# A change to a kernel

A Trainium2 kernel in raw Bass. Each change is traced through the code before it is run; then its result is given, and at the end why.

## The inputs

From the reference program:

~~~python
kernel_name = 'mk_flamingo_gated_d2_seqx_r8_3b70f5'
~~~

The reference program's inputs, by name, type and shape:

~~~text
x: float32 [32, 128, 128]
ctx_1024: float32 [32, 128, 128]
g_xattn: float32 [2]
g_ffn: float32 [2]
L0_xattn_ifgate_w: float32 [16, 384]
L0_xattn_ifgate_b: float32 [16]
L0_xattn_outnorm_w: float32 [128]
L0_ffn_W1: float32 [512, 128]
L0_ffn_b1: float32 [512]
L0_ffn_W2: float32 [128, 512]
L0_ffn_b2: float32 [128]
L1_ffn_gate_weight: float32 [8, 128]
L1_ffn_w1: float32 [8, 512, 128]
L1_ffn_b1: float32 [8, 512]
L1_ffn_w2: float32 [8, 128, 512]
L1_ffn_b2: float32 [8, 128]
~~~

## The kernel

This version passes the check below. Parts that the changes do not touch are left out, as marked.

~~~python
import math
from contextlib import ExitStack
import concourse.bass as bass
import concourse.mybir as mybir
F32 = mybir.dt.float32
BF16 = mybir.dt.bfloat16
I16 = mybir.dt.int16
I32 = mybir.dt.int32
U32 = mybir.dt.uint32
ALU = mybir.AluOpType
ACT = mybir.ActivationFunctionType
AX = mybir.AxisListType.X
P = 128
B = 32
D = 128
NH, DH = 8, 16
HID = 512
NC = HID // P
E = 8
G4 = B // 4
TOK = B * P
KTH = 4 * 128 * 6
MAGIC = 12582912.0
BIG = 1e30
LN_EPS, NORM_EPS, BACKEND_EPS = 1e-5, 1e-6, 5e-5
GATE_CAP = 15.0
VW = DH + 1
HALF = P // 2
QC = P // 2
LAG = 4
EACH = 2
NSTEP = HALF + LAG
RTW = QC + 1
GROUPS = (NSTEP - LAG + EACH - 1) // EACH
PAIRS = NSTEP // 2
# ... lines 36 to 41 stand in the diff
SLACK = 0.41
LOG_A = 2.0 / (2.0 ** 23 * math.log2(RADIX))
LOG_B = 2.0 * (HALF - 0.5 + (0.043 - 127.0) / math.log2(RADIX))
XCUTS = [(512, 1024), (1024, 2048), (2048, 3072), (3072, 4096)]
SEARCH_AT = 48
SHIFT = [31] + [29 - 2 * n for n in range(15)] + [0]
ROUNDS = len(SHIFT)
COUNT_AT = {SEARCH_AT + 5 * n: n for n in range(ROUNDS)}
NS = 2
APPLIED = (1, 4, 5, 6, 7)
def program(nc, x, ctx_, g_x, g_f, if_w, if_b, on_w, a_w1, a_b1, a_w2, a_b2, gate_w, m_w1, m_b1, m_w2, m_b2, out):
    with ExitStack() as stack:
        def sb(name, shape, dt=F32):
            return stack.enter_context(nc.sbuf_tensor(name, shape, dt))
        def sem(name):
            return stack.enter_context(nc.semaphore(name))
        xs = sb("xs", [P, B, D])
        cs = sb("cs", [P, B, D])
        xn_w1 = sb("xn_w1", [P, B * D])
        kT_w2 = sb("kT_w2", [P, B * D])
        A = sb("A", [P, 16384])
        Bm = sb("Bm", [P, 14848])
        slab = sb("slab", [P, 2048])
        slab2 = sb("slab2", [P, 512])
        PS = stack.enter_context(nc.psum_tensor("PS", [P, 8, 512], F32))
        xn = xn_w1[:].rearrange("p (b d) -> p b d", b=B)
        kT = kT_w2
        qTm = A[:, 0:8192].rearrange("p (r c) -> p r c", r=2)
        bmask = A[:, 8192:9216].bitcast(BF16).rearrange("p (k h t) -> p k h t", k=4, h=4)
        av = A[:, 10240:12288].rearrange("p (w g t) -> p w g t", w=2, g=G4)
        av_res = A[:, 12288:14336].rearrange("p (w g t) -> p w g t", w=2, g=G4)
        av_late, res_late = (Bm[:, a:a + 1024].rearrange("p (w g t) -> p w g t", w=2, g=4) for a in (6656, 7680))
# ... lines 74 to 83 left out
        hid = A[:, 0:16384].rearrange("p (c t) -> p c t", c=NC)
# ... lines 85 to 87 left out
        hqi = Bm[:, 0:8192].bitcast(I16).rearrange("p (c t) -> p c t", c=NC)
        xqi = Bm[:, 8192:10240].bitcast(I16)
# ... lines 90 to 94 left out
        rooted = A[:, 12288:16384].rearrange("p (b j) -> p b j", b=B)
        rows_dram = nc.dram_tensor("rooted_rows", (HALF, 2, B, P), F32, kind="Internal").ap()
        dsq = Bm[:, 0:4096].rearrange("p (b j) -> p b j", b=B)
        dd = A[:, QC:QC + NSTEP * QC].rearrange("p (s j) -> p s j", j=QC)
        mins = A[:, 0:NSTEP * QC].rearrange("p (s j) -> p s j", j=QC)
        two_rows = lambda a: A[:, a:a + 2 * QC].bitcast(BF16).rearrange("p (k s j) -> p k s j", k=2, s=2)
# ... lines 101 to 108 left out
        kb = A[:, 8192:8192 + NSTEP * QC].bitcast(BF16).rearrange("p (s j) -> p s j", j=P)
# ... lines 110 to 117 left out
        w1h = xn_w1[:, 0:2048].bitcast(BF16).rearrange("p (e c t) -> p e c t", e=E, c=NC)
        w1l = xn_w1[:, 2048:4096].bitcast(BF16).rearrange("p (e c t) -> p e c t", e=E, c=NC)
# ... lines 120 to 127 left out
        pwh = sb("pwh", [P, QC], BF16)
# ... lines 129 to 162 left out
        qs = sb("qs", [P, 40])
# ... lines 164 to 166 left out
        wqb = xn_w1[:, 3584:4096].bitcast(BF16)
        w1q = slab2[:, 0:256].bitcast(BF16)
        w2q = slab2[:, 256:512].bitcast(BF16).rearrange("p (c d) -> p c d", c=NC)
        aa = sb("aa", [P, B])
        ee = sb("ee", [2 * B, HALF + 1])
        pathm = Bm[:, 4096:8192].rearrange("p (b j) -> p b j", b=B)
        hmm = sb("hmm", [P, 2, B])
        selw = A[:, 16000:16384].bitcast(BF16).rearrange("p (k n) -> p k n", k=3)
        eT = sb("eT", [P, 2, B])
        ec = sb("ec", [P, B])
        square = Bm[:, 6656:7680].bitcast(BF16).rearrange("p (b d) -> p b d", b=B // 2)
        cstat = Bm[:, 7680:7776].rearrange("p (b w) -> p b w", w=6)
        cmean = Bm[:, 7776:7808].rearrange("p (b w) -> p b w", w=2)
        wraw = slab[:, 0:2048].rearrange("p (s c) -> p s c", s=4)
        lg = A[:, 15360:15616].rearrange("p (b e) -> p b e", b=B)
        gts = A[:, 15616:15872].rearrange("p (b e) -> p b e", b=B)
        gparts = A[:, 0:384].bitcast(BF16).rearrange("p (g w) -> p g w", g=G4)
        gpT = A[0:96, 384:896].bitcast(BF16)
        b2parts = A[0:96, 896:1152].bitcast(BF16)
        sel = sb("sel", [P, 16])
        seli = sb("seli", [P, 16], U32)
        key, ones32, step = (seli[:, k:k + 1] for k in range(3))
        cand, digit, base = seli[:, 4:7], seli[:, 8:11], seli[:, 12:15]
        ykept = Bm[:, 0:NS * 4096]
        gbias = Bm[:, NS * 4096:(NS + 1) * 4096]
        S = {n: sem(n) for n in (
            "pool_step", "dve_step", "act_step",
            "consts_made", "mask_swapped", "small_in", "b2_in", "small_turned", "small_kept", "tg_ready",
            "csq_done", "aa_turned", "bn_done", "ln_sqrt", "ln_done", "shift_ready", "ln_half", "q_turned", "c_turned", "q_kept", "k_kept",
            "gates_summed", "gates_kept", "gates_turned", "gates_biased", "gates_capped", "nlf_ready", "cumsum_done", "a_ready", "a_turned",
            "m_ready", "m_turned", "m_tok_ready", "expnm_ready", "av_ready", "cut_done", "left_over", "part_ready", "mblk_ready", "vaug_ready",
            "out_cleared", "ld_ready", "sc_ready", "exp_done", "prod_done", "av_done", "ot_kept", "o_turned", "o_kept",
            "gain_ready", "norm_step", "onto_step", "osq_done", "osum_done", "root_step", "roots_ready", "weighted", "x2_ready",
# ... lines 200 to 206 stand in the diff
            "x4_scales", "x4_even", "x4_odd", "x4_turned", "x4_kept", "x4_split", "logits_done", "count_ready", "count_all", "late_added", "bias_added", "gb_kept",
            "b2_split", "gl_ready", "gt_turned", "gt_kept", "gb_done", "h_ready", "h_gelu", "h_low_pool", "h_low_dve", "y_ready",
            "y_added", "stored")}
        x_in = [sem(f"x_in{c}") for c in range(4)]
        ctx_in = [sem(f"ctx_in{c}") for c in range(4)]
        raw_in = [sem(f"raw_in{c}") for c in range(4)]
        rows_in = x_in + ctx_in[:1]
        def bank(n, a=0, b=512):
            return PS[:, n, a:b]
        def bankb(n):
            return PS[:, n, 0:256].bitcast(BF16)
        bias_bank_b = PS[:, 6, :].bitcast(BF16)
        def expansion_bank(g):
            return 2 + g if g in (2, 3) else 6 + g % 2
        def turned_bank(g):
            return 7 - g % 2 if g else 6
        def rows_of(j, left=False):
            if j:
                return res_late if left else av_late
            return (av_res if left else av)[:, :, 0:4]
        def flat(v, w):
            return v[:, w].rearrange("p g t -> p (g t)")
        def side(v, j):
            return v[:, :, 4 * j:4 * j + 4]
        def g4(ap, g):
            return ap[:, 4 * g:4 * g + 4]
        def four(ap):
            return ap.rearrange("p (k t) -> p k t", k=4)
        def rep(ap, n):
            return ap.unsqueeze(1).to_broadcast([ap.shape[0], n, ap.shape[1]])
        def kept(m):
            return oall[:, 4 * (m % 4):4 * (m % 4) + 4, :].rearrange("p b (s w) -> p (b s) w", s=2)
# ... lines 239 to 245 left out
            return ap.unsqueeze(2).to_broadcast([ap.shape[0], ap.shape[1], n])
        def raw_load(sp, n):
            if n >= 4:
                sp.wait_ge(S["raw_turned"], n - 3)
            if n < E:
                dst, src = four(wraw[:, n % 4, :]), m_w1[n].rearrange("(c p) d -> p c d", c=NC)
            else:
                dst, src = wraw[:, n % 4, :], m_w2[n - E]
            sp.dma_start(dst, src).then_inc(raw_in[n % 4], 16)
        def weights(n):
            return (w1h, w1l) if n < E else (w2h, w2l)
        block = stack.enter_context(nc.Block())
        @block.sync
        def _(sp):
            small = [(ifw_n, if_w), (ifb_b[:], if_b.partition_broadcast(P)),
                     (onw_b[:], on_w.partition_broadcast(P)),
                     (tgr[:, 0:2], g_x.partition_broadcast(P)), (tgr[:, 2:4], g_f.partition_broadcast(P)),
                     (ab1_n, a_b1.rearrange("(c p) -> c p", c=NC)), (ab2_b[:], a_b2.partition_broadcast(P)),
                     (gw_n, gate_w), (mb1_n, m_b1.rearrange("e (c p) -> (e c) p", c=NC))]
            for c in range(4):
                sp.dma_start(xs[:, 8 * c:8 * c + 8], x[8 * c:8 * c + 8].rearrange("b t d -> t b d")).then_inc(x_in[c], 16)
                sp.dma_start(cs[:, 8 * c:8 * c + 8], ctx_[8 * c:8 * c + 8].rearrange("b t d -> t b d")).then_inc(ctx_in[c], 16)
                if c == 0:
                    for dst, src in small:
                        sp.dma_start(dst, src).then_inc(S["small_in"], 16)
            sp.wait_ge(S["consts_made"], 1)
            for copy in range(3):
                for k in range(4):
                    r = 32 * copy + 8 * k
                    sp.dma_start(b2blk[r:r + 8, k, :], m_b2).then_inc(S["b2_in"], 16)
            sp.dma_start(w1n.rearrange("p (c d) -> p c d", c=NC), a_w1.rearrange("(c p) d -> p c d", c=NC)).then_inc(S["aw_in"], 16)
            sp.dma_start(w2n, a_w2).then_inc(S["aw_in"], 16)
            sp.wait_ge(S["ffn2_added"], 1)
# ... lines 279 to 290 stand in the diff
            for n in range(4, 2 * E):
                raw_load(sp, n)
            for k, blk in enumerate([*range(NS, 3 * NS), *range(NS)]):
                sp.wait_ge(S["bias_added"], k + 1)
                sp.dma_start(out[4 * blk:4 * blk + 4].rearrange("b t d -> t b d"), g4(xs, blk)).then_inc(S["stored"], 16)
            for blk in range(3 * NS, G4):
                sp.wait_ge(S["y_added"], blk * E + (E + 2))
                sp.dma_start(out[4 * blk:4 * blk + 4].rearrange("b t d -> t b d"), g4(xs, blk)).then_inc(S["stored"], 16)
            sp.wait_ge(S["stored"], 16 * G4)
        @block.gpsimd
        def _(pool):
            steps = [0]
            def link(ins):
                steps[0] += 1
                ins.then_inc(S["pool_step"], 1)
                pool.wait_ge(S["pool_step"], steps[0])
            pool.memset(identf[:], 0.0)
            pool.memset(identb[:], 0.0)
            pool.memset(tri[:], 1.0)
            pool.memset(neg[:], 0.0)
            pool.memset(ones[:], 1.0)
            pool.memset(pm[:, 13:14], -0.5)
            pool.iota(pidx[:, 0:1], [[0, 1]], base=0, channel_multiplier=1)
            pool.iota(hidx[:], [[1, 8]], base=0, channel_multiplier=0)
            pool.iota(iota2[:], [[2, P]], base=0, channel_multiplier=0, allow_small_or_imprecise_dtypes=True)
            link(pool.memset(b2blk[:], 0.0))
            line = [[1, P]]
            pool.affine_select(out=identf[:], in_=identf[:], compare_op=ALU.not_equal, fill=1.0, base=0, pattern=line, channel_multiplier=-1)
            pool.affine_select(out=identb[:], in_=identb[:], compare_op=ALU.not_equal, fill=1.0, base=0, pattern=line, channel_multiplier=-1)
            pool.affine_select(out=tri[:], in_=tri[:], compare_op=ALU.is_ge, fill=0.0, base=0, pattern=line, channel_multiplier=-1)
            pool.affine_select(out=neg[:], in_=neg[:], compare_op=ALU.is_ge, fill=-BIG, base=0, pattern=line, channel_multiplier=-1).then_inc(S["consts_made"], 1)
            pool.wait_ge(S["consts_made"], 1)
# ... lines 323 to 339 left out
                f = lambda k: fin[:, k, 32 * m:32 * m + 32]
                t = osq[:, m % 2]
                chain(pool.tensor_tensor(f(2), f(0), f(0), ALU.mult), m, 1)
                chain(pool.tensor_tensor(f(2), f(2), f(1), ALU.mult), m, 2)
                chain(pool.tensor_scalar(f(2), f(2), -0.5, 1.5, ALU.mult, ALU.add), m, 3)
                chain(pool.tensor_tensor(f(0), f(0), f(2), ALU.mult), m, 4)
                chain(pool.tensor_tensor(by_head(t), heads(m)[:, :, :, 0:DH], spread_out(f(0)), ALU.mult), m, 5)
                chain(pool.tensor_tensor(four(t), four(t), rep(onw_b[:], 4), ALU.mult), m, 6)
            def onto(m):
                pool.tensor_tensor(g4(xs, m), g4(xs, m), four(osq[:, m % 2]), ALU.add).then_inc(S["x2_ready"], 1)
            for m in range(G4 - 1):
                normed(m)
                onto(m)
            m = G4 - 1
            pool.wait_ge(S["x2_ready"], m)
            pool.wait_ge(S["o_kept"], B)
            for k in range(4):
                ins = pool.tensor_tensor(osq[:, (m + 1) % 2, P * k:P * k + P].rearrange("p (n j w) -> p n j w", n=2, j=4),
                                         heads(m)[:, 2 * k:2 * k + 2, :, 0:DH],
                                         onw_b[:].rearrange("p (n j w) -> p n j w", n=2, j=4), ALU.mult)
            ins.then_inc(S["weighted"], 1)
            pool.wait_ge(S["x2_ready"], G4)
            link(pool.tensor_copy(less, identf[:]))
            link(pool.memset(less[0:1, :], -1.0))
            pool.memset(less[0:1, 0:1], 0.0).then_inc(S["less_made"], 1)
            pool.memset(negm, 0.0)
            link(pool.memset(mirror, 0.0))
            line = [[1, HALF]]
            pool.affine_select(out=negm[:, 0:HALF], in_=negm[:, 0:HALF], compare_op=ALU.not_equal, fill=-1.0, base=HALF, pattern=line, channel_multiplier=-1)
            pool.affine_select(out=negm[:, HALF:P], in_=negm[:, HALF:P], compare_op=ALU.not_equal, fill=-1.0, base=1 - P, pattern=line, channel_multiplier=1)
            pool.affine_select(out=mirror[:, 0:HALF], in_=mirror[:, 0:HALF], compare_op=ALU.not_equal, fill=1.0, base=0, pattern=line, channel_multiplier=-1)
            pool.affine_select(out=mirror[:, HALF:P], in_=mirror[:, HALF:P], compare_op=ALU.not_equal, fill=1.0, base=1 - P, pattern=line, channel_multiplier=1).then_inc(S["mirror_made"], 1)
# ... lines 372 to 377 stand in the diff
            pool.wait_ge(S["ln_half"], 1)
            pool.tensor_tensor(xs[:], xs[:], rep(ab2_b[:], B), ALU.add).then_inc(S["b2_added"], 1)
            pool.wait_ge(S["hq_ready"], G4)
            link(pool.memset(dd[HALF:P, 0:LAG], 0.0))
            link(pool.memset(dd[0:HALF, HALF:NSTEP], 0.0))
            pool.wait_ge(S["ffn2_done"], G4)
            pool.memset(rt[:, 0, 1:RTW], BIG)
            link(pool.memset(rt[:, :, 0:1], BIG))
            pool.memset(rr[:, 0:1], BIG)
            pool.memset(rt[0:HALF, 0, 0:1], 0.0).then_inc(S["rt_ready"], 1)
            def split_x4(g):
                pool.wait_ge(S["x4_kept"], g + 2)
                w = slice(512 * g, 512 * g + 512)
                pool.tensor_tensor(x4l[:, w], x4f[:, g], x4h[:, w], ALU.subtract).then_inc(S["x4_split"], 1)
            def low(blk, e, c):
                pool.wait_ge(S["h_gelu"], blk * (E * NC) + (e * NC + c + 5))
# ... lines 394 to 400 stand in the diff
                    split_x4(e - 2)
            split_x4(G4 - 2)
            split_x4(G4 - 1)
            with pool.Fori(1, NS) as blk:
                for e in range(E):
                    for c in range(NC):
                        low(blk, e, c)
            for c in range(NC):
                low(NS, 0, c)
            b2f = b2blk[:].rearrange("p k d -> p (k d)")
            pool.wait_ge(S["b2_in"], 16 * 12)
            link(pool.tensor_copy(b2parts, b2f))
            pool.tensor_tensor(b2parts[64:96], b2f[64:96], b2parts[64:96], ALU.subtract).then_inc(S["b2_split"], 1)
        @block.scalar
        def _(act):
            steps = [0]
            def link(ins):
                steps[0] += 1
                ins.then_inc(S["act_step"], 1)
                act.wait_ge(S["act_step"], steps[0])
            def ln(n, halves=(0, 1)):
                for h in halves:
                    act.wait_ge(S["bn_done"], 2 * n + h + 1)
                    if n == 1 and h == 0:
                        w = slice(16 * h, 16 * h + 16)
                        link(act.activation(lnt[:, 5, w], lnt[:, 4, w], ACT.Ln, bias=cst[:, 0:1]))
                        act.activation(lnt[:, 7, w], lnt[:, 5, w], ACT.Exp, scale=-0.5).then_inc(S["ln_sqrt"], 1)
                        continue
                    act.activation(lnt[:, 5, 16 * h:16 * h + 16], lnt[:, 4, 16 * h:16 * h + 16], ACT.Sqrt, bias=cst[:, 0:1]).then_inc(S["ln_sqrt"], 1)
            act.sem_inc(S["h_gelu"], 4)
            act.preload_act_table_set("sqrt_and_others")
            def keep_ctx(g):
# ... lines 433 to 487 left out
            act.wait_ge(S["scale_ready"], 1)
            act.activation(wtmp[:, 0:HID], w1n, ACT.Identity, scale=qs[:, 2:3], bias=cst[:, 2:3])
            act.activation(wtmp[:, HID:2 * HID], w2n, ACT.Identity, scale=qs[:, 3:4], bias=cst[:, 2:3]).then_inc(S["w_scaled"], 1)
# ... lines 491 to 520 left out
            for b in range(B):
                weights_exp(b, 0)
                weights_exp(b, 1)
                if b == 5:
                    act.wait_ge(S["power_ready"], 1)
                    act.activation(pwf[:], iota2[:], ACT.Exp, scale=0.5 * LN_R, bias=cst[:, 4:5]).then_inc(S["powers_made"], 1)
                    act.activation(pwh[:], iota2[:, 0:QC], ACT.Exp, scale=0.5 * LN_R, bias=pm[:, 10:11]).then_inc(S["powers_made"], 1)
# ... lines 528 to 559 left out
            def scale_x(c):
# ... lines 561 to 563 left out
                act.activation(xqi[:, w], xn_w1[:, w], ACT.Copy, scale=qs[:, 8:9]).then_inc(S["x_scaled"], 1)
            act.wait_ge(S["scale_ready"], 2)
# ... lines 566 to 570 left out
            def move_keys(nb):
                act.wait_ge(S["k_less"], nb + 1)
# ... lines 573 to 575 left out
                act.activation(own[:, :, 1, ::-1], less_first[:, :, 1], ACT.Identity, bias=identf[:, 0:1]).then_inc(S["k_moved"], 1)
            keep_xqT(0)
            for nb in range(G4):
                if nb + 1 < G4:
                    keep_xqT(nb + 1)
                for c in range(NC):
                    act.wait_ge(S["ffn1_done"], NC * nb + c + 1)
                    act.activation(hid[:, c, 512 * nb:512 * nb + 512], bank(2 + c), ACT.Gelu, scale=qs[:, 12:13],
# ... lines 584 to 593 left out
            act.wait_ge(S["scale_ready"], 3)
            for nb in range(G4):
                part = (slice(2 if nb < 2 else 0, NC), slice(512 * nb, 512 * nb + 512))
                act.activation(hqi[:, *part], hid[:, *part], ACT.Copy, scale=qs[:, 16:17]).then_inc(S["h_scaled"], 1)
            ln(2, (0,))
            def norm_column(g):
                act.wait_ge(S["ln_done"], 2 * G4 - 4 + g + 1)
                act.activation(xn[:, 4 * g:4 * g + 4, 0], lnt[:, 6, 4 * g:4 * g + 4], ACT.Copy).then_inc(S["x3_normed"], 1)
            def keep_x3(g):
                act.wait_ge(S["x3T_turned"], g + 1)
                if g >= 2:
                    act.wait_ge(S["dsum_done"], g - 1)
                act.activation(xT2[:, g % 2, :], bank(g % 2), ACT.Copy, scale=-2.0).then_inc(S["x3T_kept"], 1)
            def root_distances(g):
                act.wait_ge(S["dsq_ready"], g + 1)
                own = slice(4 * g, 4 * g + 4)
                act.activation(rooted[0:HALF, own], dsq[0:HALF, own], ACT.Sqrt).then_inc(S["rooted_done"], 1)
                act.activation(rooted[HALF:P, own, ::-1], dsq[HALF:P, own], ACT.Sqrt).then_inc(S["rooted_done"], 1)
# ... lines 612 to 623 left out
            def pass_edges(e):
                s0, s1 = EACH * e, min(EACH * e + EACH, NSTEP - LAG)
                act.wait_ge(S["row_done"], s1)
                act.activation(rt[HALF:P, s0 + LAG + 1:s1 + LAG + 1, 0], rt[0:HALF, s0 + 1:s1 + 1, QC], ACT.Copy).then_inc(S["edge_kept"], 1)
            def move_codes(m):
                s0 = LAG + MOVE * m
                act.wait_ge(S["code_step"], 2 * (s0 + MOVE))
                act.activation(kb[0:HALF, MOVE * m:MOVE * m + MOVE, QC:P], kb[HALF:P, s0:s0 + MOVE, 0:QC], ACT.Copy).then_inc(S["w_moved"], 1)
            act.wait_ge(S["rt_ready"], 1)
# ... lines 633 to 660 left out
            def x4_apply(g):
                act.wait_ge(S["x4_scales"], 1)
# ... lines 663 to 733 left out
        def _(dve):
            steps = [0]
            def link(ins):
                steps[0] += 1
                ins.then_inc(S["dve_step"], 1)
                dve.wait_ge(S["dve_step"], steps[0])
            def ts(out, a, s1, s2, op0, op1=ALU.bypass):
                return dve.tensor_scalar(out, a, s1, s2, op0, op1)
# ... lines 742 to 757 left out
                    link(dve.scalar_tensor_tensor(out=t, in0=lnt[:, 4, w], scalar=LN_EPS, in1=t, op0=ALU.add, op1=ALU.mult))
                    link(ts(t, t, -0.5, 1.5, ALU.mult, ALU.add))
                    link(dve.tensor_tensor(y, y, t, ALU.mult))
                else:
                    link(dve.reciprocal(lnt[:, 7, w], lnt[:, 5, w]))
            def ln_apply(h, src, dst, groups=range(4)):
                for b in range(16 * h + 4 * groups[0], 16 * h + 4 * groups[-1] + 4):
                    ins = ts(dst[:, b, :], src[:, b, :], lnt[:, 3, b:b + 1], lnt[:, 7, b:b + 1], ALU.subtract, ALU.mult)
                    if b % 4 == 3:
                        ins.then_inc(S["ln_done"], 1)
            def norms(h):
                w = slice(16 * h, 16 * h + 16)
                link(dve.tensor_tensor(lnt[:, 6, w], lnt[:, 4, w], lnt[:, 7, w], ALU.mult))
                dve.scalar_tensor_tensor(out=lnt[:, 6, w], in0=lnt[:, 6, w], scalar=-0.5 * D, in1=lnt[:, 7, w], op0=ALU.mult, op1=ALU.mult)
            def ln(n, src, dst, src_ready=None):
                for h in range(2):
                    for b in range(16 * h, 16 * h + 16):
                        if src_ready is not None:
                            src_ready(b)
                        ins = dve.bn_stats(bns[:, b, :], src[:, b, :])
                    link(ins)
                    ln_stats(n, h)
                for h in range(2):
                    ln_scales(n, h)
                    ln_apply(h, src, dst)
            def spread(n):
                dve.wait_ge(S["mm_turned"], n + 1)
                link(dve.tensor_reduce(gq[0:2, 0:1], PS[0:2, 7, 0:P], AX, ALU.max))
                ts(gq[0:2, 2:4], identf[0:2, 0:2], gq[0:2, 0:1], None, ALU.mult).then_inc(S["mm_global"], 1)
                dve.wait_ge(S["mm_spread"], n + 1)
                link(dve.tensor_copy(mm[:, 2:4], bank(7, P, P + 2)))
            def affine(o):
                q = lambda k: qs[:, o + k:o + k + 1]
# ... lines 791 to 796 stand in the diff
                ts(q(3), q(2), -1.0, 127.0, ALU.mult, ALU.add)
                link(ts(q(2), q(2), -1.0, -128.0, ALU.mult, ALU.add))
            dve.sem_inc(S["y_added"], 2)
            dve.memset(cst[:, 0:1], LN_EPS)
            dve.memset(cst[:, 2:3], MAGIC)
            dve.memset(cst[:, 3:4], 1.0)
            dve.memset(cst[:, 4:5], (0.5 - HALF) * LN_R)
            dve.wait_ge(S["consts_made"], 1)
            ts(pidx[:, 1:2], pidx[:, 0:1], 2, 3, ALU.logical_shift_right, ALU.bitwise_and)
            ts(pidx[:, 5:6], pidx[:, 0:1], 4, 3, ALU.logical_shift_right, ALU.bitwise_and)
            ts(pidx[:, 2:3], pidx[:, 0:1], 4, 1, ALU.logical_shift_right, ALU.bitwise_and)
            ts(pidx[:, 3:4], pidx[:, 0:1], 3, None, ALU.bitwise_and)
            link(ts(pidx[:, 4:5], pidx[:, 0:1], 6, None, ALU.logical_shift_right))
            ts(pm[:, 0:1], pidx[:, 2:3], 0.0, None, ALU.is_equal)
            ts(pm[:, 1:2], pidx[:, 2:3], 1.0, None, ALU.is_equal)
            ts(pm[:, 2:3], pidx[:, 1:2], 1.0, -1.0, ALU.is_ge, ALU.mult)
            ts(pm[:, 3:4], pidx[:, 1:2], 2.0, -1.0, ALU.is_ge, ALU.mult)
            ts(pm[:, 4:5], pidx[:, 1:2], 3.0, None, ALU.is_lt)
            dve.tensor_copy(pm[:, 5:6], pidx[:, 3:4])
            for k in range(4):
                ts(pm[:, 6 + k:7 + k], pidx[:, 5:6], float(k), None, ALU.is_equal)
            ts(pm[:, 10:11], pidx[:, 4:5], QC * LN_R, (0.5 - HALF) * LN_R + math.log(DIAG_W), ALU.mult, ALU.add).then_inc(S["power_ready"], 1)
            ts(pm[:, 11:12], pidx[:, 4:5], 1.0, -0.5, ALU.mult, ALU.add)
            ts(pm[:, 12:13], pidx[:, 4:5], -2.0 * (P - 1) - 2.0 * SLACK, SLACK, ALU.mult, ALU.add)
            link(dve.tensor_copy(hidf[:], hidx[:]))
            link(ts(hpos[:], hidf[:], pm[:, 5:6], None, ALU.is_equal))
            ts(hneg[:], hpos[:], -1.0, None, ALU.mult)
            for k in range(4):
                ts(selb[:, k, :], ones[:], pm[:, 6 + k:7 + k], None, ALU.mult)
                ins = ts(bmask[:, k], last(hpos[:, 0:4], P), pm[:, 6 + k:7 + k], None, ALU.mult)
            link(ins)
            dve.memset(gw, 0.0)
# ... lines 829 to 865 left out
            link(ts(qs[:, 0:2], mm[:, 2:4], 1.0 / 127.0, 1e-8, ALU.mult, ALU.max))
            dve.reciprocal(qs[:, 2:4], qs[:, 0:2]).then_inc(S["scale_ready"], 1)
# ... lines 868 to 988 left out
                    dve.scalar_tensor_tensor(out=lnt[:, 1, 0:16], in0=lnt[:, 3, 0:16], scalar=-1.0, in1=lnt[:, 7, 0:16],
                                             op0=ALU.mult, op1=ALU.mult).then_inc(S["shift_ready"], 1)
            def late_norm(m):
                t = osq[:, (m + 1) % 2]
                f = fin[:, 0, 32 * m:32 * m + 32]
                dve.wait_ge(S["roots_ready"], m + 1)
                link(dve.reciprocal(f, f))
                dve.wait_ge(S["weighted"], 1)
                link(dve.tensor_tensor(by_head(t), by_head(t), spread_out(f), ALU.mult))
                dve.tensor_tensor(g4(xs, m), g4(xs, m), four(t), ALU.add).then_inc(S["x2_ready"], 1)
            m = G4 - 1
            x_range(m - 2, 0)
            x_range(m - 2, 1)
            divisors(m)
            mean_squares(m)
            x_stats(m - 1)
            x_range(m - 1, 0)
            late_norm(m)
            link(x_stats(m))
            ln_stats(1, 1)
            x_range(m - 1, 1)
            x_range(m, 0)
            link(x_range(m, 1))
            ln_scales(1, 1)
            link(dve.tensor_tensor(hmm[:], hmm[:], rep(lnt[:, 3, :], 2), ALU.subtract))
            link(dve.tensor_tensor(hmm[:], hmm[:], rep(lnt[:, 7, :], 2), ALU.mult))
            link(ts(hmm[:, 1, :], hmm[:, 1, :], -1.0, None, ALU.mult))
            dve.tensor_reduce(mm[:, 0:2], hmm[:], AX, ALU.max).then_inc(S["mm_ready"], 1)
            dve.wait_ge(S["wq_turned"], 2)
            ln_apply(1, xs, xn, range(0, 1))
            spread(1)
            affine_x = 20
# ... lines 1021 to 1029 stand in the diff
                w = slice(*XCUTS[c])
                dve.wait_ge(S["x_scaled"], c + 1)
                ts(xq[:, w], xqi[:, w], qs[:, affine_x + 2:affine_x + 3], qs[:, affine_x + 3:affine_x + 4],
                   ALU.max, ALU.min).then_inc(S["xq_ready"], 1)
            cut_x(0)
            ln_apply(1, xs, xn, range(1, 3))
            cut_x(1)
            ln_apply(1, xs, xn, range(3, 4))
            for nb in range(G4):
                for c0, c1 in ((0, 2), (2, 4)) if nb == 0 else ((0, NC),):
                    dve.wait_ge(S["gelu_done"], NC * nb + c1)
                    v = hid[:, c0:c1, 512 * nb:512 * nb + 512]
                    dve.tensor_reduce(hmm[:, 0, NC * nb + c0:NC * nb + c1], v, AX, ALU.max)
                    ins = dve.tensor_reduce(hmm[:, 1, NC * nb + c0:NC * nb + c1], v, AX, ALU.min)
            link(ins)
            dve.tensor_reduce(mm[:, 0:1], hmm[:, 0, :], AX, ALU.max)
            link(dve.tensor_reduce(mm[:, 4:5], hmm[:, 1, :], AX, ALU.min))
            ts(mm[:, 1:2], mm[:, 4:5], -1.0, None, ALU.mult).then_inc(S["mm_ready"], 1)
# ... lines 1048 to 1057 stand in the diff
                                         op0=ALU.mult, op1=ALU.add).then_inc(S["ffn2_added"], 1)
            def x3_stats(g):
                dve.wait_ge(S["ffn2_added"], g + 1)
                for b in range(4 * g, 4 * g + 4):
                    ins = dve.bn_stats(bns[:, b, :], xs[:, b, :])
                return ins
# ... lines 1064 to 1071 stand in the diff
                if nb >= 1:
                    add2(nb - 1)
                if nb >= 2:
                    ins = x3_stats(nb - 2)
            link(ins)
            ln_stats(2, 0)
            def square_distances(g):
                dve.wait_ge(S["dsum_done"], g + 1)
                for k in range(4):
                    ins = ts(dsq[:, 4 * g + k, :], bank(2 + g % 2, P * k, P * k + P), aa[:, 4 * g + k:4 * g + k + 1], 0.0, ALU.add, ALU.max)
                ins.then_inc(S["dsq_ready"], 1)
            add2(G4 - 1)
            x3_stats(G4 - 2)
            ln_scales(2, 0)
            norms(0)
            ln_apply(0, xs, xn, range(0, 2))
            link(x3_stats(G4 - 1))
            ln_stats(2, 1)
            ln_apply(0, xs, xn, range(2, 3))
            dve.wait_ge(S["csq_done"], 3)
            square_distances(0)
            ln_apply(0, xs, xn, range(3, 4))
            ln_scales(2, 1)
            norms(1)
            ln_apply(1, xs, xn, range(0, 1))
            square_distances(1)
            ln_apply(1, xs, xn, range(1, 2))
            square_distances(2)
            ln_apply(1, xs, xn, range(2, 3))
            square_distances(3)
            ln_apply(1, xs, xn, range(3, 4))
            for g in range(4, G4):
                square_distances(g)
            def codes(k, part):
                rows, n = slice(2 * k, 2 * k + 2), k % 2
                if part == 0:
                    ins = dve.tensor_tensor(u_t[:, n], rt[:, rows, 0:QC], rt[:, rows, 1:RTW], ALU.is_gt)
                elif part == 1:
                    ins = dve.tensor_tensor(l_t[:, n], rt[:, 2 * k + 1:2 * k + 3, 0:QC], mins[:, rows], ALU.is_ge)
                elif part == 2:
                    dve.wait_ge(S["code_step"], 4 * k + 2)
                    ins = dve.tensor_tensor(m_t[:, n], l_t[:, n], rep(pwh[:], 2), ALU.mult)
                else:
                    dve.wait_ge(S["code_step"], 4 * k + 3)
                    ins = dve.scalar_tensor_tensor(out=kb[:, rows, 0:QC], in0=u_t[:, n], scalar=1.0, in1=m_t[:, n], op0=ALU.add, op1=ALU.mult)
                ins.then_inc(S["code_step"], 1)
            dve.wait_ge(S["powers_made"], 2)
            dve.wait_ge(S["rt_ready"], 1)
# ... lines 1120 to 1126 stand in the diff
                if s >= 2:
                    codes(s // 2 - 1, 2 * (s % 2))
                if s >= LAG and (s - LAG) % EACH == 0:
                    dve.wait_ge(S["edge_kept"], (s - LAG) // EACH + 1)
                dve.wait_ge(S["min_done"], s + 1)
                dve.tensor_tensor_scan(rt[:, s + 1, 1:RTW], mins[:, s], dd[:, s], rt[:, s + 1, 0:1], ALU.min, ALU.add).then_inc(S["row_done"], 1)
                if s >= 2:
                    codes(s // 2 - 1, 2 * (s % 2) + 1)
            dve.wait_ge(S["row_done"], NSTEP)
            for part in range(4):
                codes(PAIRS - 1, part)
            def meet(ins, i):
                ins.then_inc(S["meet_step"], 1)
                dve.wait_ge(S["meet_step"], i)
            dve.wait_ge(S["meet_done"], 1)
            rest = PS[0:B, 3, P:2 * P]
            meet(dve.tensor_copy(rr[:, 1:P + 1], PS[0:B, 3, 0:P]), 1)
            meet(dve.tensor_tensor(m64, rr[:, 0:P], rr[:, 1:P + 1], ALU.min), 2)
            dve.tensor_tensor(u64, rr[:, 0:P], rr[:, 1:P + 1], ALU.is_gt)
            meet(dve.tensor_tensor(tot, m64, rest, ALU.add), 3)
            dve.scalar_tensor_tensor(out=w64, in0=u64, scalar=1.0, in1=pwf[0:B], op0=ALU.add, op1=ALU.mult)
            meet(dve.tensor_reduce(crossing[:, 0:1], tot, AX, ALU.min), 4)
            meet(dve.scalar_tensor_tensor(out=m64, in0=tot, scalar=crossing[:, 0:1], in1=pwf[0:B], op0=ALU.is_le, op1=ALU.mult,
                                          accum_out=crossing[:, 1:2]), 5)
            dve.reciprocal(crossing[:, 3:4], crossing[:, 1:2]).then_inc(S["crossed"], 1)
            meet(dve.scalar_tensor_tensor(out=u64, in0=tot, scalar=crossing[:, 0:1], in1=w64, op0=ALU.is_le, op1=ALU.mult,
                                          accum_out=crossing[:, 2:3]), 6)
            meet(ts(ee[0:B, HALF:HALF + 1], crossing[:, 2:3], DIAG_W, None, ALU.mult), 7)
            dve.wait_ge(S["code_step"], 4 * PAIRS)
            dve.wait_ge(S["w_moved"], MOVES)
            dve.wait_ge(S["enter_ready"], 1)
            for i in reversed(range(HALF)):
# ... lines 1159 to 1199 left out
            def x4_scales(g0, g1):
# ... lines 1201 to 1215 left out
                dve.tensor_tensor(t(1), t(3), t(7), ALU.mult).then_inc(S["x4_scales"], 1)
            def x4_apply(g):
                for b in range(4 * g, 4 * g + 4):
                    ins = ts(x4[:, b, :], xs[:, b, :], lnt[:, 3, b:b + 1], lnt[:, 7, b:b + 1], ALU.add, ALU.mult)
                    if g == 0:
                        ins.then_inc(S["x4_even"], 1)
                if g:
                    ins.then_inc(S["x4_even"], 1)
# ... lines 1224 to 1245 left out
            x4_scales(1, G4 - 1)
            dve.wait_ge(S["x4_scales"], 1)
# ... lines 1248 to 1350 left out
        def _(pe):
# ... lines 1352 to 1432 left out
            pe.wait_ge(S["scale_ready"], 1)
# ... lines 1434 to 1500 left out
            def turn_xq(nb):
                if nb < 4:
                    pe.wait_ge(S["xq_ready"], min(nb, 2) + 1)
# ... lines 1504 to 1511 left out
            def shift_keys(nb):
                if nb == 0:
                    pe.wait_ge(S["less_made"], 1)
                else:
                    pe.wait_ge(S["k_moved"], nb)
                pe.matmul(bank(6), less, kT[:, 512 * nb:512 * nb + 512], start=True, stop=True).then_inc(S["k_less"], 1)
# ... lines 1518 to 1531 left out
            pe.wait_ge(S["mirror_made"], 1)
            pe.wait_ge(S["csq_done"], 2)
            pe.wait_ge(S["k_moved"], G4)
# ... lines 1535 to 1545 left out
            def turn_x3(g):
                if g < 2:
                    pe.wait_ge(S["ffn2_added"], G4 - 1 + g)
                pe.wait_ge(S["x3_normed"], g + 1)
                if g >= 2:
                    pe.wait_ge(S["x3T_kept"], g - 1)
                for k in range(4):
                    ins = pe.transpose(bank(g % 2, P * k, P * k + P), xn[:, 4 * g + k, :], identf[:])
                ins.then_inc(S["x3T_turned"], 1)
            def squared_distances(g):
                pe.wait_ge(S["x3T_kept"], g + 1)
                pe.wait_ge(S["k_moved"], g + 1)
                if g >= 2:
                    pe.wait_ge(S["dsq_ready"], g - 1)
# ... lines 1560 to 1563 left out
                ins.then_inc(S["dsum_done"], 1)
# ... lines 1565 to 1569 left out
            for q in range(2):
                rows = slice(HALF * q, HALF * q + HALF)
                pe.wait_ge(S["row_done"], HALF + LAG * q)
                pe.transpose(PS[0:HALF, q, 0:HALF], rt[rows, HALF + LAG * q, 1:RTW], identf[rows, rows]).then_inc(S["meet_turned"], 1)
            for q in range(2):
                pe.wait_ge(S["meet_kept"], q + 1)
                pe.matmul(PS[0:B, 3, QC * q:QC * q + QC], zt[:, HALF * q:HALF * q + B], identf[HALF:P, HALF:P], start=True, stop=True)
                ins = pe.matmul(PS[0:B, 3, P + QC * (1 - q):P + QC * (1 - q) + QC], zt[:, HALF * q + B:HALF * q + 2 * B], flip, start=True, stop=True)
# ... lines 1578 to 1624 left out
            def turn_x4(g):
                if g in APPLIED:
                    pe.wait_ge(S["x4_even"], 5 + APPLIED.index(g))
# ... lines 1628 to 1635 left out
                for k in range(4):
                    if g == 0:
                        pe.wait_ge(S["x4_even"], k + 1)
# ... lines 1639 to 1655 left out
            def hidden(blk, e):
                xw = slice(512 * blk, 512 * blk + 512) if isinstance(blk, int) else bass.ds(blk * 512, 512)
                first = isinstance(blk, int) and blk == e == 0
                if first:
# ... lines 1660 to 1665 left out
                for c in range(NC):
                    pe.wait_ge(S["h_gelu"], blk * (E * NC) + (e * NC + c + 1))
                    if not first:
# ... lines 1669 to 1788 left out
~~~

## The check

Each version is built for the chip and then run in the instruction-level simulator with its race detector on. The run must end, and the outputs must be finite and agree with the reference within bounds. A version can fail by a data race, a semaphore race, a deadlock, NaN or inf, wrong values, a read of memory that it has not written, or a refusal by the build. The simulator fills memory that was never written with NaN and refuses most reads of bytes that still belong to an earlier tile.

## Change 1, to the kernel above

~~~diff
--- before.py
+++ after.py
@@ -36,6 +36,7 @@
 MOVE = 4
 MOVES = HALF // MOVE
 ROWCUTS = (0, LAG, 8, 20, 40, NSTEP)
+DIRECT = B - 8
 RADIX = 3.8
 LN_R = math.log(RADIX)
 UP_W, DIAG_W, MEET_W = 1.079, 0.5395, 1.5
@@ -200,7 +201,7 @@
             "mm_ready", "mm_turned", "mm_global", "mm_spread", "scale_ready", "x_scaled", "xq_ready", "xq_late",
             "xq_turned", "xqT_kept", "aw_in", "w_scaled", "wq_ready", "wq_turned", "wq_kept",
             "ffn1_done", "gelu_done", "h_scaled", "hq_ready", "b2_added", "ffn2_done", "ffn2_added",
-            "less_made", "k_less", "k_moved", "x3_normed", "x3T_turned", "x3T_kept", "dsum_done", "dsq_ready", "mirror_made", "rooted_done", "rows_stored", "rt_ready", "row_done", "min_done", "edge_kept",
+            "less_made", "k_less", "k_moved", "x3_normed", "x3T_turned", "x3T_kept", "dsum_done", "dsq_ready", "mirror_made", "rooted_done", "rows_stored", "late_stored", "rt_ready", "row_done", "min_done", "edge_kept",
             "power_ready", "powers_made", "code_step", "w_moved", "meet_turned", "meet_kept", "meet_done", "meet_step", "crossed", "enter_ready", "track_logged",
             "track_done", "e_turned", "e_kept", "far_ready", "path_ready", "expanded", "expanded_added",
             "raw_turned", "raw_kept", "w_left", "w_split",
@@ -279,12 +280,21 @@
             for n in range(4):
                 raw_load(sp, n)
             for g in range(G4):
+                if g == G4 - 1:
+                    sp.wait_ge(S["rows_stored"], 16 * 2 * (G4 - 2))
+                    for c in range(2):
+                        sp.dma_start(dd[B * c:B * c + DIRECT, 0:LAG],
+                                     rows_dram[0:LAG, c, 0:DIRECT, 0:QC].rearrange("i b j -> b i j")).then_inc(rows_in[0], 16)
                 for c in range(2):
                     sp.wait_ge(S["rooted_done"], 2 * g + c + 1)
-                    sp.dma_start(rows_dram[:, c, 4 * g:4 * g + 4], rooted[HALF * c:HALF * c + HALF, 4 * g:4 * g + 4]).then_inc(S["rows_stored"], 16)
-            sp.wait_ge(S["rows_stored"], 16 * 2 * G4)
-            for k in range(len(ROWCUTS) - 1):
-                for q in range(2 if k else 1):
+                    sp.dma_start(rows_dram[:, c, 4 * g:4 * g + 4], rooted[HALF * c:HALF * c + HALF, 4 * g:4 * g + 4]).then_inc(
+                        S["rows_stored"] if g < G4 - 2 else S["late_stored"], 16)
+                    if g == G4 - 1:
+                        for i in range(LAG):
+                            sp.dma_start(dd[B * c + DIRECT:B * c + B, i], rooted[HALF * c + i:HALF * c + i + 1, DIRECT:B, 0:QC]).then_inc(rows_in[0], 16)
+            sp.wait_ge(S["late_stored"], 16 * 2 * 2)
+            for k in range(1, len(ROWCUTS) - 1):
+                for q in range(2):
                     r0, r1 = ROWCUTS[k] - LAG * q, min(ROWCUTS[k + 1] - LAG * q, HALF)
                     sp.dma_start(dd[HALF * q:HALF * q + HALF, r0 + LAG * q:r1 + LAG * q],
                                  rows_dram[r0:r1, :, :, QC * q:QC * q + QC].rearrange("i c b j -> (c b) i j")).then_inc(rows_in[k], 16)
@@ -372,6 +382,7 @@
             for c in (2, 3):
                 w = slice(*XCUTS[c])
                 pool.wait_ge(S["x_scaled"], c + 1)
+                pool.wait_ge(S["xq_ready"], 1)
                 pool.tensor_scalar(xq[:, w], xqi[:, w], qs[:, 22:23], qs[:, 23:24], ALU.max, ALU.min).then_inc(S["xq_late"], 1)
             pool.wait_ge(S["scale_ready"], 2)
             pool.wait_ge(S["ln_done"], G4 + 4)
@@ -394,7 +405,7 @@
                 pool.tensor_tensor(hl[:, e % 2, c, :], hf[:, e % 2, c, :], hh[:, e % 2, c, :], ALU.subtract).then_inc(S["h_low_pool"], 1)
             for e in range(E):
                 if e == 2:
-                    pool.wait_ge(S["x4_scales"], 1)
+                    pool.wait_ge(S["x4_even"], 5)
                 for c in range(NC):
                     low(0, e, c)
                 if e >= 3:
@@ -791,6 +802,8 @@
                 link(dve.tensor_tensor(q(0), mm[:, 2:3], mm[:, 3:4], ALU.add))
                 link(ts(q(1), q(0), 1.0 / 255.0, 1e-8, ALU.mult, ALU.max))
                 link(dve.reciprocal(q(0), q(1)))
+            def zero_point(o):
+                q = lambda k: qs[:, o + k:o + k + 1]
                 link(ts(q(2), q(0), mm[:, 3:4], MAGIC, ALU.mult, ALU.add))
                 link(ts(q(2), q(2), MAGIC, -128.0, ALU.subtract, ALU.add))
                 link(ts(q(2), q(2), -128.0, 127.0, ALU.max, ALU.min))
@@ -1021,9 +1034,9 @@
             affine(affine_x)
             dve.tensor_copy(qs[:, 8:9], qs[:, affine_x:affine_x + 1])
             dve.tensor_tensor(qs[:, 12:13], qs[:, affine_x + 1:affine_x + 2], qs[:, 0:1], ALU.mult).then_inc(S["scale_ready"], 1)
-            first = xn_w1[:, 0:512]
             dve.wait_ge(S["ln_half"], 1)
-            link(ts(xqi[:, 0:512], first, qs[:, affine_x:affine_x + 1], None, ALU.mult))
+            ts(xqi[:, 0:512], xn_w1[:, 0:512], qs[:, affine_x:affine_x + 1], None, ALU.mult)
+            zero_point(affine_x)
             ts(xq[:, 0:512], xqi[:, 0:512], qs[:, affine_x + 2:affine_x + 3], qs[:, affine_x + 3:affine_x + 4],
                ALU.max, ALU.min).then_inc(S["xq_ready"], 1)
             def cut_x(c):
@@ -1048,10 +1061,14 @@
             spread(2)
             affine_h = 24
             affine(affine_h)
+            dve.tensor_copy(qs[:, 16:17], qs[:, affine_h:affine_h + 1]).then_inc(S["scale_ready"], 1)
+            dve.wait_ge(S["scale_ready"], 3)
+            def scale_half(nb):
+                return ts(hqi[:, 0:2, 512 * nb:512 * nb + 512], hid[:, 0:2, 512 * nb:512 * nb + 512], qs[:, 16:17], None, ALU.mult)
+            scale_half(0)
+            zero_point(affine_h)
             link(dve.tensor_tensor(qs[:, 13:14], qs[:, affine_h + 1:affine_h + 2], qs[:, 1:2], ALU.mult))
             link(dve.tensor_tensor(qs[:, 13:14], qs[:, 13:14], tg[:, 2:3], ALU.mult))
-            dve.tensor_copy(qs[:, 16:17], qs[:, affine_h:affine_h + 1]).then_inc(S["scale_ready"], 1)
-            dve.wait_ge(S["scale_ready"], 3)
             def add2(nb):
                 dve.wait_ge(S["ffn2_done"], nb + 1)
                 dve.scalar_tensor_tensor(out=g4(xs, nb), in0=four(bank(nb % 2)), scalar=qs[:, 13:14], in1=g4(xs, nb),
@@ -1064,8 +1081,8 @@
             dve.wait_ge(S["b2_added"], 1)
             for nb in range(G4):
                 w = slice(512 * nb, 512 * nb + 512)
-                if nb < 2:
-                    link(ts(hqi[:, 0:2, w], hid[:, 0:2, w], qs[:, 16:17], None, ALU.mult))
+                if nb == 1:
+                    link(scale_half(1))
                 dve.wait_ge(S["h_scaled"], nb + 1)
                 ts(hq[:, :, w], hqi[:, :, w], qs[:, affine_h + 2:affine_h + 3], qs[:, affine_h + 3:affine_h + 4],
                    ALU.max, ALU.min).then_inc(S["hq_ready"], 1)
@@ -1120,7 +1137,7 @@
             for s in range(NSTEP):
                 if s in ROWCUTS[:-1]:
                     k = ROWCUTS.index(s)
-                    dve.wait_ge(rows_in[k], 16 + (32 if k else 16))
+                    dve.wait_ge(rows_in[k], 16 + (32 if k else 32 + 32 * LAG))
                 if s:
                     dve.wait_ge(S["row_done"], s)
                 dve.tensor_tensor(mins[:, s], rt[:, s, 1:RTW], rt[:, s, 0:QC], ALU.min).then_inc(S["min_done"], 1)
~~~

### Trace

1. Hunks in diff order.
 - `DIRECT = B - 8` = 24.
 - New semaphore `late_stored`.
 - SP: the `rows_stored` count is split. The k = 0 reload of `dd[0:64, 0:4]` becomes 2 loads from `rows_dram` plus 8 copies from `rooted`, all on `rows_in[0]`. The later cuts start at k = 1.
 - Pool: `wait_ge(S["xq_ready"], 1)` before the xq clamps; the gate at e == 2 moves from `x4_scales` 1 to `x4_even` 5.
 - DVE: `affine` is cut in two (`zero_point`). The x path and the h path signal `scale_ready` before `zero_point`. `scale_half(0)` is issued before the `b2_added` wait.
 - DVE: the `rows_in[0]` wait becomes 16 + 32 + 32*LAG.

2. Store counts. Groups 0..5 make 12 stores of 16 on `rows_stored`, so 192. SP waits for `16 * 2 * (G4 - 2)` = 192, the full count. Groups 6 and 7 make 4 stores on `late_stored`, so 64, and SP waits for `16 * 2 * 2` = 64. Neither wait can be met by a partial completion, because no other printed increment exists on either semaphore. A left-out wait on `rows_stored` above 192 would hang, but none is printed.

3. Does the direct load read stored rows? It reads `rows_dram[0:4, c, 0:24, 0:64]`. Batches 0..23 are groups 0..5, all stored at 192. Group 6 stores may be in flight, but they write batches 24..27, which are disjoint. DRAM ordering is through a full completion count, which the Trainium skill's DMA page requires for a DMA that reads what another wrote.

4. Do the late copies carry the right values? The old load mapped partition c*32+b to `rows_dram[i, c, b, 0:64]`, and a store makes that `rooted[64c+i, b, 0:64]`. The new copy writes `dd[32c+24 : 32c+32, i]` from `rooted[64c+i : 64c+i+1, 24:32, 0:64]`: the same element. First trip c = 0, i = 0: partitions 24..31 from partition 0. Last trip c = 1, i = 3: partitions 56..63 from partition 67. The mirrored order of the upper half is already in `rooted`. Partitions written are 0..23, 24..31, 32..55 and 56..63, for s 0..3, so no hole is left.

5. Are the source bytes ready? For c = 0 SP has waited for `rooted_done` 15: groups 0..6 in both halves and group 7's lower half. For c = 1 it is 16, which adds the upper half. ACT issues them in order and its queue is strict FIFO. Closed by `sp.wait_ge(S["rooted_done"], 2 * g + c + 1)`.

6. Operand legality. The destination is [8, 64] and the source is [1, 8, 64]: 512 elements each. The source takes its partition from dim 0, and its later dims step 128 and 1 inside one row, from batch 24 to the row's end. No partition is stepped in a later dim. The unit leading dim makes the ranks differ; the Trainium skill does not say whether a builder balances that. This is a small residual risk.

7. Count on `rows_in[0]`, which is `x_in[0]`. The initial x load gives 16. New: 2 direct loads (32) and 2 * LAG = 8 copies (128). The total is 176, and the wait is 16 + 32 + 128 = 176. It is the full sum, so several DMAs sharing it does no harm. Earlier waits for 16 are long past. For k = 1..4 two DMAs give 48, as `16 + 32` asks. With k = 0 dropped, `for q in range(2)` matches the old set: k = 1, q = 1 has r0 = 0, r1 = 4 and writes `dd[64:128, 4:8]`.

8. The new early write into dd. `dd[0:64, 0:4]` is A columns 64..319, formerly hid. Hid's readers are DVE reduces and `scale_half`, and ACT scaling. DVE passes them before `square_distances`, and ACT before `root_distances`, so `rooted_done` 12 follows all. Pool's zeroing touches partitions 64..127 for s 0..3 and s 64.. for the lower ones: disjoint. `mins` is written only after 176. Whether a left-out view (xT2, for one) lies on these columns is not shown.

9. The dropped implication: `rows_in[0]` at 176 no longer proves groups 6 and 7 are stored. What can overwrite `rooted` batches 24..31 (A 15360..16383) during s = 0..3? `mins` writes A 0..255; `kb` rows 0 and 1 write around 8192. `u_t`, `l_t` and `m_t` have left-out offsets. `lg`, `gts` and `selw` overlap but have late users. At s = 4 the `rows_in[1]` wait restores the implication, since SP issues k = 1 after `late_stored` 64. Nothing printed reaches the region earlier.

10. x quantisation. `affine` ends with a linked reciprocal; `qs[:, 8:9]` and `qs[:, 12:13]` are then written and `scale_ready` goes to 2. ACT needs only those two. Pool's clamps read `qs[:, 22:24]`, which `zero_point` now writes after `scale_ready`. Is Pool protected? Its new wait for `xq_ready` 1 is met only by the clamp that follows `zero_point`, so both columns are complete. In `zero_point`, q(3) is unlinked but is followed by the linked q(2) on the same FIFO engine. The unlinked scaling into `xqi[:, 0:512]` precedes all those links, so the later clamp reads landed bytes. `mm[:, 3:4]` is untouched meanwhile.

11. Does the Pool wait make a cycle? DVE reaches `xq_ready` 1 after `ln_half`, which it already needed at that place. Pool's work behind the wait is `xq_late` and `b2_added`, and DVE waits for `b2_added` only later. PE needs `xq_ready` before `xq_late`. No cycle is visible, although the `ln_half` producer is left out.

12. h quantisation. `scale_ready` 3 is carried by the copy to `qs[:, 16:17]`, and DVE waits for it. `scale_half(0)` writes hqi c 0..1, t 0..511: Bm 0..255 and 2048..2303. It now precedes `b2_added`. Does Pool still read those bytes? All `gelu_done` counts have been met, so ffn1 and its xq inputs are finished and Pool is past `xq_late`; its remaining work before `b2_added` is the add on `xs`. ACT's part for nb < 2 starts at c = 2, so it is disjoint. The links in `zero_point` complete the write before the nb = 0 clamp, and nb = 1 has `link(scale_half(1))`. `qs[:, 13:14]` is still linked before `add2`. The clamp columns 26 and 27 are read only by DVE in the printed lines.

13. Pool's gate at e == 2. `x4_even` gets 4 from group 0 and its fifth from group 1, as PE's `5 + APPLIED.index(g)` confirms. DVE's apply(1) comes after `x4_scales` 1, so the gate is later on the same chain. A cycle would need DVE to wait for Pool's e = 2 outputs before apply(1); those lines are left out.

14. Weighing. No printed line yields a certain fault. The riskiest new access is the read of `rooted` straight into dd while groups 6 and 7 are still being stored. Its producer side closes on the `rooted_done` wait and its consumer side on the exact 176. Residual risks are unseen aliases at A 64..319 and 15360.., and the rank difference of the copy. The forecast is a pass.

Verdict before the run: it passes the check (chance of passing: 77 in 100).

### Result

The version passed the check. It also gave the right result on a Trainium2 chip.

## Why change 1 passed

A near version failed with a semaphore race:

~~~text
SemaphoreRace: SP (I-118) waits for semaphore $190 rows_stored >= 192, which can be met by SP (I-90) (incremented it to 16), SP (I-92) (incremented it to 32), SP (I-94) (incremented it to 48), SP (I-96) (incremented it to 64), SP (I-98) (incremented it to 80), SP (I-100) (incremented it to 96), SP (I-102) (incremented it to 112), SP (I-104) (incremented it to 128), SP (I-106) (incremented it to 144), SP (I-108) (incremented it to 160), SP (I-110) (incremented it to 176), SP (I-112) (incremented it to 192) and also by SP (I-94) (incremented it to 48), SP (I-96) (incremented it to 64), SP (I-98) (incremented it to 80), SP (I-100) (incremented it to 96), SP (I-102) (incremented it to 112), SP ( [cut]
~~~

From that version to this one:

~~~diff
--- before.py
+++ after.py
@@ -202,5 +202,5 @@
             "xq_turned", "xqT_kept", "aw_in", "w_scaled", "wq_ready", "wq_turned", "wq_kept",
             "ffn1_done", "gelu_done", "h_scaled", "hq_ready", "b2_added", "ffn2_done", "ffn2_added",
-            "less_made", "k_less", "k_moved", "x3_normed", "x3T_turned", "x3T_kept", "dsum_done", "dsq_ready", "mirror_made", "rooted_done", "rows_stored", "rt_ready", "row_done", "min_done", "edge_kept",
+            "less_made", "k_less", "k_moved", "x3_normed", "x3T_turned", "x3T_kept", "dsum_done", "dsq_ready", "mirror_made", "rooted_done", "rows_stored", "late_stored", "rt_ready", "row_done", "min_done", "edge_kept",
             "power_ready", "powers_made", "code_step", "w_moved", "meet_turned", "meet_kept", "meet_done", "meet_step", "crossed", "enter_ready", "track_logged",
             "track_done", "e_turned", "e_kept", "far_ready", "path_ready", "expanded", "expanded_added",
@@ -288,9 +288,10 @@
                 for c in range(2):
                     sp.wait_ge(S["rooted_done"], 2 * g + c + 1)
-                    sp.dma_start(rows_dram[:, c, 4 * g:4 * g + 4], rooted[HALF * c:HALF * c + HALF, 4 * g:4 * g + 4]).then_inc(S["rows_stored"], 16)
+                    sp.dma_start(rows_dram[:, c, 4 * g:4 * g + 4], rooted[HALF * c:HALF * c + HALF, 4 * g:4 * g + 4]).then_inc(
+                        S["rows_stored"] if g < G4 - 2 else S["late_stored"], 16)
                     if g == G4 - 1:
                         for i in range(LAG):
                             sp.dma_start(dd[B * c + DIRECT:B * c + B, i], rooted[HALF * c + i:HALF * c + i + 1, DIRECT:B, 0:QC]).then_inc(rows_in[0], 16)
-            sp.wait_ge(S["rows_stored"], 16 * 2 * G4)
+            sp.wait_ge(S["late_stored"], 16 * 2 * 2)
             for k in range(1, len(ROWCUTS) - 1):
                 for q in range(2):
~~~

The place most likely to break is the early read `rows_dram[0:LAG, c, 0:DIRECT, 0:QC]`, batches 0..23, issued while stores of group 6 may still be in flight. It must prove that all 12 stores of groups 0..5 have landed.

Here those 12 stores are the only increments of `rows_stored`: 12 × 16 = 192, exactly the value waited for. `S["rows_stored"] if g < G4 - 2 else S["late_stored"]` keeps the other 4 stores apart, and `sp.wait_ge(S["late_stored"], 16 * 2 * 2)` takes their full 64.

In the near version every store incremented `rows_stored`. Group 6's two stores were issued before the wait, so 14 stores (224) could feed a wait for 192. The message says this: I-90 to I-112 meet it, and so does a set that begins at I-94. That set needs later stores to make up the count, likely group 6's; their ids are cut. The earlier kernel was protected because it waited for the total, `16 * 2 * G4` = 256.

The deciding rule is in the message and on the DMA skill page: DMAs in flight that share a semaphore can fill a count before an earlier one has landed, so a count proves it only if it needs every increment that is ordered neither after the wait nor after the increments it counts. The near version on a chip: not run.

The trace in hindsight. Step 2 decided it: 12 stores give 192, 4 give 64, and "no other printed increment exists on either semaphore". Step 3 used that for the early read. Step 14 named the direct read of `rooted` as riskiest, while the near version broke at the wait that Step 2 had closed.



Steps 8, 9, 11 and 13 leaned on left-out lines (aliases of `A`, the `ln_half` producer, DVE order before group 1), and Step 6 on unknown rank handling. The pass settles for the simulator that the [8, 64] from [1, 8, 64] copy builds and that no race or deadlock appears there. The correct chip run shows right values in that run only.

To carry over. When a wait is moved to an earlier point in a stream of DMAs on one semaphore, add up every increment issued before it. If the sum exceeds the waited value and the later increments are not ordered after the counted ones, the wait does not prove that the earlier transfers landed: the wait has to be for the total, or the later ones need their own semaphore or a wait that orders them after the earlier ones.
